# A change to a kernel

A Trainium2 kernel in Tile for eight cores. Each change is traced through the code before it is run; then its result is given, and at the end why.

## The inputs

From the reference program:

~~~python
kernel_name = 'mk_prb_d1_jaxref_r8_591e25'
~~~

The reference program's inputs, by name, type and shape, before any split over the cores:

~~~text
L0_attn_x: bfloat16 [8, 256, 128]
L0_attn_WQ: bfloat16 [16, 8, 128]
L0_attn_WK: bfloat16 [16, 8, 128]
L0_attn_WV: bfloat16 [16, 8, 128]
L0_attn_WO: bfloat16 [128, 128]
L0_attn_gamma: bfloat16 [128]
L0_attn_beta: bfloat16 [128]
L0_ffn_expert_tokens: bfloat16 [8, 128]
L0_ffn_W1: bfloat16 [8, 128, 512]
L0_ffn_b1: bfloat16 [8, 512]
L0_ffn_W2: bfloat16 [8, 512, 512]
L0_ffn_b2: bfloat16 [8, 512]
L0_ffn_W3: bfloat16 [8, 512, 128]
L0_ffn_b3: bfloat16 [8, 128]
~~~

## The kernel

This version passes the check below.

~~~python
import ml_dtypes
import numpy as np
from concourse import mybir
BF = mybir.dt.bfloat16
F32 = mybir.dt.float32
I32 = mybir.dt.int32
U32 = mybir.dt.uint32
ALU = mybir.AluOpType
ACTF = mybir.ActivationFunctionType
AX = mybir.AxisListType
ET = mybir.EngineType
CORES = ("core_a", "core_b", "hbm")
GROUP = [list(range(8))]
B = 8
S = 256
D = 128
H = 512
E = 8
NH = 16
DH = 8
CAP = 96
HC = CAP // 2
PAD = 98
ROUNDS = -(-S // CAP)
EPS = 1e-5
MAGIC = 0x5F3759DF
def input_shard_spec():
    return {
        "L0_attn_x": (CORES, None, None),
        "L0_ffn_W1": (CORES, None, None),
        "L0_ffn_b1": (CORES, None),
        "L0_ffn_W2": (CORES, None, None),
        "L0_ffn_b2": (CORES, None),
        "L0_ffn_W3": (CORES, None, None),
    }
def _consts():
    cols, at = [], {}
    def put(name, a):
        a = np.asarray(a, np.float32)
        at[name] = (sum(c.shape[1] for c in cols), a.shape[1])
        cols.append(a)
    p = np.arange(128)
    perm = np.zeros((128, 128))
    for m in range(64):
        perm[2 * m + 1, 2 * m] = -1.0
        perm[2 * m, 2 * m + 1] = 1.0
    put("perm", perm)
    blk = p[:, None] // DH == p[None, :] // DH
    put("center", np.eye(128) - blk / DH)
    put("slot", (p[:, None] % 32 // 8 == np.arange(4)[None, :]))
    head = p // DH
    decay = 1.0 - 2.0 ** (-5.0 - head.astype(np.float64))
    put("blockdiag", blk * (decay**128)[:, None])
    freq = 10.0 ** (-4.0 * (np.arange(0, DH, 2) / DH))
    ang = np.arange(S)[None, :] * freq[(p % DH) // 2][:, None]
    local = (np.arange(S) % 128)[None, :]
    up = decay[:, None] ** local
    down = decay[:, None] ** (-local)
    early = sum(c.shape[1] for c in cols)
    put("qcos", np.cos(ang) * up)
    put("qsin", np.sin(ang) * up)
    put("kcos", np.cos(ang) * down)
    put("ksin", np.sin(ang) * down)
    return np.concatenate(cols, 1).astype(ml_dtypes.bfloat16), at, early
def kernel(tc, ins, outs):
    nc = tc.nc
    table, at, early = _consts()
    ctab = nc.inline_tensor(table, name="ctab")
    out = outs[0][:, :, :]
    def flat(t):
        return t[(slice(None),) * len(t.shape)].flatten()
    with (
        tc.sbuf_pool(name="const", bufs=1) as cp,
        tc.sbuf_pool(name="work", bufs=1) as wp,
        tc.psum_pool(name="mm", bufs=3) as pmm,
        tc.psum_pool(name="sm", bufs=3) as psm,
        tc.psum_pool(name="acc", bufs=1) as pacc,
        tc.manual_schedule(engines={ET.PE, ET.Activation, ET.DVE, ET.SP}),
    ):
        def mm(name, shape, dt=F32):
            return pmm.tile(shape, dt, name=name, tag="mm")
        def sm(name, shape, dt=F32):
            return psm.tile(shape, dt, name=name, tag="sm")
        x_nat = cp.tile([128, 2, D], BF, name="x_nat")
        nc.sync.dma_start(x_nat[:], ins["L0_attn_x"][0].rearrange("(p t) d -> p t d", t=2))
        et = cp.tile([8, D], BF, name="et")
        nc.scalar.dma_start(et[:], ins["L0_ffn_expert_tokens"][:, :])
        ct = cp.tile([128, early], BF, name="ct")
        nc.sync.dma_start(ct[:], ctab[:, :early])
        wqkv = cp.tile([128, 3, D], BF, name="wqkv")
        for i, n in enumerate(("WQ", "WK", "WV")):
            nc.sync.dma_start(wqkv[:, i, :], flat(ins["L0_attn_" + n]).rearrange("(p d) -> p d", d=D))
        rotab = cp.tile([128, 4, S], BF, name="rotab")
        nc.sync.dma_start(rotab[:], ctab[:, early:].rearrange("p (i s) -> p i s", i=4))
        w1 = cp.tile([128, H], BF, name="w1")
        nc.sync.dma_start(w1[:], ins["L0_ffn_W1"][0])
        w2 = cp.tile([128, 4, H], BF, name="w2")
        nc.sync.dma_start(w2[:], ins["L0_ffn_W2"][0].rearrange("(k p) h -> p k h", p=128))
        w3 = cp.tile([128, 4, D], BF, name="w3")
        nc.sync.dma_start(w3[:], ins["L0_ffn_W3"][0].rearrange("(k p) d -> p k d", p=128))
        wo = cp.tile([128, D], BF, name="wo")
        nc.sync.dma_start(wo[:], ins["L0_attn_WO"][:, :])
        b3 = cp.tile([8, D], BF, name="b3")
        nc.sync.dma_start(b3[:], ins["L0_ffn_b3"][:, :])
        ones = cp.tile([128, 128], BF, name="ones")
        nc.vector.memset(ones[:], 1.0)
        eps = cp.tile([128, 1], F32, name="eps")
        nc.vector.memset(eps[:], EPS)
        ident = cp.tile([128, 128], BF, name="ident")
        nc.gpsimd.affine_select(
            ident[:], ones[:], pattern=[[-1, 128]], compare_op=ALU.is_equal, fill=0.0, base=0, channel_multiplier=1
        )
        cmat = cp.tile([128, 128], BF, name="cmat")
        nc.vector.tensor_scalar(cmat[:], ident[:], 1.0 / D, None, ALU.subtract)
        upper = cp.tile([128, 128], BF, name="upper")
        nc.gpsimd.affine_select(
            upper[:], ones[:], pattern=[[1, 128]], compare_op=ALU.is_ge, fill=0.0, base=0, channel_multiplier=-1
        )
        iota8 = cp.tile([128, 8], BF, name="iota8")
        nc.gpsimd.iota(iota8[:], [[1, 8]], base=0, channel_multiplier=0, allow_small_or_imprecise_dtypes=True)
        iota = cp.tile([128, CAP, E], BF, name="iota")
        nc.gpsimd.iota(iota[:], [[1, CAP], [0, E]], base=1, channel_multiplier=0, allow_small_or_imprecise_dtypes=True)
        rows = cp.tile([10, 128], BF, name="rows")
        nc.gpsimd.dma_start(rows[0:4, :], flat(ins["L0_ffn_b1"]).rearrange("(r c) -> r c", c=128))
        nc.gpsimd.dma_start(rows[4:8, :], flat(ins["L0_ffn_b2"]).rearrange("(r c) -> r c", c=128))
        nc.gpsimd.dma_start(rows[8:9, :], flat(ins["L0_attn_gamma"]).rearrange("(r c) -> r c", c=128))
        nc.gpsimd.dma_start(rows[9:10, :], flat(ins["L0_attn_beta"]).rearrange("(r c) -> r c", c=128))
        dummy = cp.tile([128, 1], F32, name="dummy")
        nc.scalar.activation(dummy[:], eps[:], ACTF.Sqrt)
        def c(name):
            lo, n = at[name]
            return ct[:, lo : lo + n]
        ps_f = [pacc.tile([128, D], F32, name=f"ps_f{t}") for t in range(2)]
        def warm(n):
            for _ in range(n):
                nc.tensor.matmul(ps_f[0][:], ones[:], ones[:], start=True, stop=True, skip_group_check=True)
        warm(16)
        ps_x = sm("ps_x", [128, 2, 128], BF)
        for t in range(2):
            nc.tensor.transpose(ps_x[:, t, :], x_nat[:, t, :], ident[:])
        ps_e = sm("ps_e", [128, 8], BF)
        nc.tensor.transpose(ps_e[:], et[:], ident[0:8, 0:8])
        xT = wp.tile([128, 2, 128], BF, name="xT")
        nc.scalar.copy(xT[:], ps_x[:])
        st = wp.tile([128, 2, 6], F32, name="st")
        mv = wp.tile([128, 2, 2], F32, name="mv")
        nc.vector.bn_stats(st[:, 0, :], x_nat[:, 0, :])
        eT = wp.tile([128, 8], BF, name="eT")
        nc.vector.tensor_copy(eT[:], ps_e[:])
        warm(3)
        ps_ec = sm("ps_ec", [128, 8])
        nc.tensor.matmul(ps_ec[:], cmat[:], eT[:], start=True, stop=True)
        nc.vector.bn_stats(st[:, 1, :], x_nat[:, 1, :])
        ecT = wp.tile([128, 2, 8], BF, name="ecT")
        nc.vector.tensor_copy(ecT[:, 0, :], ps_ec[:])
        nc.vector.tensor_tensor(ecT[:, 1, :], ps_ec[:], ecT[:, 0, :], ALU.subtract)
        for t in range(2):
            nc.vector.bn_aggr(mv[:, t, :], st[:, t, :])
        std = wp.tile([128, 2], F32, name="std")
        nc.scalar.activation(std[:], mv[:, :, 1], ACTF.Sqrt, bias=eps[:])
        nc.scalar.activation(dummy[:], eps[:], ACTF.Gelu)
        warm(5)
        ps_s = sm("ps_s", [128, 2, 8])
        for i in range(2):
            for t in range(2):
                nc.tensor.matmul(
                    ps_s[:, t, :], xT[:, t, :], ecT[:, i, :], start=(i == 0 and t == 0), stop=(i == 1),
                    skip_group_check=True,
                )
        ps_w = mm("ps_w", [128, 2, 256])
        for i in range(2):
            nc.tensor.matmul(ps_w[:, i, 0:128], wqkv[:, i, :], ident[:], start=True, stop=True)
            nc.tensor.matmul(ps_w[:, i, 128:256], wqkv[:, i, :], c("perm"), start=True, stop=True)
        wT = cp.tile([128, 2, 256], BF, name="wT")
        nc.scalar.copy(wT[:], ps_w[:])
        ps_v = sm("ps_v", [128, 128])
        nc.tensor.matmul(ps_v[:], wqkv[:, 2, :], c("center"), start=True, stop=True)
        wvT = cp.tile([128, 128], BF, name="wvT")
        nc.scalar.copy(wvT[:], ps_v[:])
        mx = wp.tile([128, 2, 8], F32, name="mx")
        ix = wp.tile([128, 2, 8], U32, name="ix")
        for t in range(2):
            nc.vector.max(mx[:, t, :], ps_s[:, t, :])
        for t in range(2):
            nc.vector.max_index(ix[:, t, :], mx[:, t, :], ps_s[:, t, :])
        eq = wp.tile([128, 2, 2, 8], BF, name="eq")
        nc.vector.tensor_tensor(
            eq[:],
            iota8[:].unsqueeze(1).unsqueeze(1).to_broadcast([128, 2, 2, 8]),
            ix[:, :, 0:2].unsqueeze(3).to_broadcast([128, 2, 2, 8]),
            ALU.is_equal,
        )
        rstd = wp.tile([128, 2], F32, name="rstd")
        nc.vector.reciprocal(rstd[:], std[:])
        mask = wp.tile([128, 2, 8], BF, name="mask")
        nc.vector.tensor_tensor(mask[:], eq[:, :, 0, :], eq[:, :, 1, :], ALU.add)
        nmr = wp.tile([128, 2], F32, name="nmr")
        nc.vector.scalar_tensor_tensor(nmr[:], mv[:, :, 0], -1.0, rstd[:], ALU.mult, ALU.mult)
        xn = wp.tile([128, 2, D], BF, name="xn")
        for t in range(2):
            nc.scalar.activation(
                xn[:, t, :], x_nat[:, t, :], ACTF.Identity, scale=rstd[:, t : t + 1], bias=nmr[:, t : t + 1]
            )
        warm(3)
        ps_p = sm("ps_p", [128, 2, 8])
        for i in range(2):
            nc.tensor.matmul(
                ps_p[:, 0:2, :], upper[:], eq[:, :, i, :], start=(i == 0), stop=False, skip_group_check=True
            )
        for i in range(2):
            nc.tensor.matmul(
                ps_p[:, 1, :], ones[:], eq[:, 0, i, :], start=False, stop=(i == 1), skip_group_check=True
            )
        val = wp.tile([128, 2, 8], BF, name="val")
        nc.vector.tensor_tensor(val[:], ps_p[:, 0:2, :], mask[:], ALU.mult)
        ps_m = sm("ps_m", [128, 8])
        nc.tensor.matmul(ps_m[:], ones[:], mask[:, 0, :], start=True, stop=False)
        nc.tensor.matmul(ps_m[:], ones[:], mask[:, 1, :], start=False, stop=True)
        warm(4)
        ps_n = sm("ps_n", [128, 2, 128], BF)
        for t in range(2):
            nc.tensor.transpose(ps_n[:, t, :], xn[:, t, :], ident[:])
        xnT = wp.tile([128, S], BF, name="xnT")
        nc.scalar.copy(xnT[:].rearrange("d (p t) -> d t p", t=2), ps_n[:])
        send = {}
        def one_hot(r, vals):
            P = wp.tile([128, 2, CAP, E], BF, name=f"P{r}", tag="P" + "x" * bool(r))
            for t in range(2):
                nc.vector.tensor_tensor(
                    P[:, t, :, :], iota[:], vals[:, t, :].unsqueeze(1).to_broadcast([128, CAP, E]), ALU.is_equal
                )
            return P
        def compact(r, P):
            ps_g = [mm(f"ps_g{r}{h}", [128, HC, E]) for h in range(2)]
            for t in range(2):
                for h in range(2):
                    nc.tensor.matmul(
                        ps_g[h][:], xn[:, t, :], P[:, t, h * HC : (h + 1) * HC, :], start=(t == 0), stop=(t == 1)
                    )
            sd = send[r]
            nc.vector.tensor_copy(sd[:, :, 0:HC].rearrange("p e c -> p c e"), ps_g[0][:])
            nc.scalar.copy(sd[:, :, HC:CAP].rearrange("p e c -> p c e"), ps_g[1][:])
        def dispatch(r):
            recv = wp.tile([128, B, PAD], BF, name=f"recv{r}", tag="recv" + "x" * bool(r))
            with tc.collective(replica_groups=GROUP, shared_outs=[recv[:]], sems=1) as cc:
                n = cc.remote_dma_broadcast_einops(
                    recv[:], send[r][:], remote_sem=cc.sems[0], rearrange="R p S f -> S p R f"
                )
                cc.wait_inc(cc.sems[0], n, acquire=[recv[:]])
            return recv
        P = one_hot(0, val)
        send[0] = wp.tile([128, E, PAD], BF, name="send0")
        nc.gpsimd.memset(send[0][:, :, CAP + 1], 0.0)
        nc.vector.reduce_max(send[0][:, :, CAP], ps_m[:].unsqueeze(1).to_broadcast([128, 8, 8]), axis=AX.X)
        compact(0, P)
        recv = dispatch(0)
        ps_q = mm("ps_q", [128, 2, S])
        for j in range(2):
            nc.tensor.matmul(ps_q[:, j, :], wT[:, 0, j * 128 : j * 128 + 128], xnT[:], start=True, stop=True)
        ps_kk = sm("ps_kk", [128, 2, S])
        for j in range(2):
            nc.tensor.matmul(ps_kk[:, j, :], wT[:, 1, j * 128 : j * 128 + 128], xnT[:], start=True, stop=True)
        ps_vv = sm("ps_vv", [128, 2, 128])
        for t in range(2):
            nc.tensor.matmul(ps_vv[:, t, :], xnT[:, t * 128 : t * 128 + 128], wvT[:], start=True, stop=True)
        ps_r = sm("ps_r", [128, 10], BF)
        nc.tensor.transpose(ps_r[:], rows[:], ident[0:10, 0:10])
        v = wp.tile([128, 2, 128], BF, name="v")
        nc.scalar.copy(v[:], ps_vv[:])
        bcol = cp.tile([128, 10], F32, name="bcol")
        nc.scalar.copy(bcol[:], ps_r[:])
        slot32 = cp.tile([128, 4], F32, name="slot32")
        nc.scalar.copy(slot32[:], c("slot"))
        mT = wp.tile([8, 2, 128], BF, name="mT")
        ps_mt = sm("ps_mt", [8, 2, 128], BF)
        for t in range(2):
            nc.tensor.transpose(ps_mt[:, t, :], mask[:, t, :], ident[:])
        nc.scalar.activation(mT[:], ps_mt[:], ACTF.Copy, scale=0.5)
        warm(16)
        for t in range(2):
            nc.tensor.matmul(ps_f[t][:], ident[:], x_nat[:, t, :], start=True, stop=False, skip_group_check=True)
            nc.tensor.matmul(ps_f[t][:], mT[:, t, :], b3[:], start=False, stop=False, skip_group_check=True)
        prod, rot = {}, {}
        for i, ps in enumerate((ps_q, ps_kk)):
            prod[i] = wp.tile([128, 2, S], BF, name=f"prod{i}")
            nc.vector.tensor_tensor(prod[i][:], ps[:], rotab[:, 2 * i : 2 * i + 2, :], ALU.mult)
        for i in range(2):
            rot[i] = wp.tile([128, S], BF, name=f"rot{i}")
        qT, kT = rot[0], rot[1]
        qm = wp.tile([128, 4, S], BF, name="qm")
        nc.vector.tensor_tensor(qT[:], prod[0][:, 0, :], prod[0][:, 1, :], ALU.add)
        nc.vector.tensor_scalar(qm[:, 0, :], qT[:], slot32[:, 0:1], None, ALU.mult)
        for i in range(2, 4):
            nc.scalar.activation(qm[:, i, :], qT[:], ACTF.Copy, scale=slot32[:, i : i + 1])
        nc.vector.tensor_tensor(kT[:], prod[1][:, 0, :], prod[1][:, 1, :], ALU.add)
        nc.vector.tensor_scalar(qm[:, 1, :], qT[:], slot32[:, 1:2], None, ALU.mult)
        PTs = {}
        def transposed(r, P, evac):
            PT = wp.tile([CAP, E, 2, 128], BF, name=f"PT{r}", tag="PT" + "x" * bool(r))
            for q in range(4):
                pt = mm(f"pt{r}{q}", [CAP, 2, 2, 128], BF)
                for e in range(2):
                    for t in range(2):
                        nc.tensor.transpose(pt[:, e, t, :], P[:, t, :, 2 * q + e], ident[:])
                evac[q](PT[:, 2 * q : 2 * q + 2, :, :], pt[:])
            PTs[r] = PT
        vcopy, acopy = nc.vector.tensor_copy, nc.scalar.copy
        A = wp.tile([128, 2, NH, 128], BF, name="A")
        def scores(t, g):
            ps = sm(f"ps_a{t}{g}", [128, 4, 128])
            nc.tensor.matmul(
                ps[:], kT[32 * g : 32 * g + 32, t * 128 : t * 128 + 128],
                qm[32 * g : 32 * g + 32, :, t * 128 : t * 128 + 128], start=True, stop=True,
            )
            nc.vector.tensor_tensor(
                A[:, t, 4 * g : 4 * g + 4, :], ps[:], upper[:].unsqueeze(1).to_broadcast([128, 4, 128]), ALU.mult
            )
        ktok = wp.tile([128, 128], BF, name="ktok")
        state = wp.tile([128, 128], BF, name="state")
        def state_of_first(step):
            if step == 0:
                ps_k = sm("ps_k", [128, 128], BF)
                nc.tensor.transpose(ps_k[:], kT[:, 0:128], ident[:])
                nc.vector.tensor_copy(ktok[:], ps_k[:])
            else:
                ps_st = sm("ps_st", [128, 128])
                nc.tensor.matmul(ps_st[:], ktok[:], v[:, 0, :], start=True, stop=True)
                nc.vector.tensor_tensor(state[:], ps_st[:], c("blockdiag"), ALU.mult)
        def mlp(r, between=lambda key: None):
            rv = recvs[r]
            x_ = "x" * bool(r)
            h1 = wp.tile([128, 4, 2, 4 * CAP], BF, name=f"h1_{r}", tag="h1" + x_)
            h2 = wp.tile([128, 4, 2, 4 * CAP], BF, name=f"h2_{r}", tag="h2" + x_)
            y = wp.tile([CAP, B, D], BF, name=f"y{r}", tag="y" + x_)
            for h in range(2):
                for m in range(4):
                    ps = mm(f"ps1_{r}{h}{m}", [128, 4 * CAP])
                    nc.tensor.matmul(
                        ps[:], w1[:, m * 128 : m * 128 + 128], rv[:, 4 * h : 4 * h + 4, :CAP], start=True, stop=True
                    )
                    nc.scalar.activation(h1[:, m, h, :], ps[:], ACTF.Gelu, bias=bcol[:, m : m + 1])
                    between((1, h, m))
            for h in range(2):
                for m in range(4):
                    ps = mm(f"ps2_{r}{h}{m}", [128, 4 * CAP])
                    for k in range(4):
                        nc.tensor.matmul(
                            ps[:], w2[:, k, m * 128 : m * 128 + 128], h1[:, k, h, :], start=(k == 0), stop=(k == 3)
                        )
                    nc.scalar.activation(h2[:, m, h, :], ps[:], ACTF.Gelu, bias=bcol[:, 4 + m : 5 + m])
                    between((2, h, m))
            for i, (lo, hi) in enumerate(((0, 4), (4, 6), (6, 8))):
                ps = mm(f"ps3_{r}{i}", [CAP, hi - lo, D])
                for b in range(lo, hi):
                    for k in range(4):
                        nc.tensor.matmul(
                            ps[:, b - lo, :], h2[:, k, b // 4, b % 4 * CAP : (b % 4 + 1) * CAP], w3[:, k, :],
                            start=(k == 0), stop=(k == 3),
                        )
                if i < 2:
                    nc.vector.tensor_scalar(y[:, lo:hi, :], ps[:], 0.5, None, ALU.mult)
                else:
                    nc.scalar.activation(y[:, lo:hi, :], ps[:], ACTF.Copy, scale=0.5)
                between((3, i, 0))
            return y
        def send_back(r, y):
            yr = wp.tile([CAP, E, D], BF, name=f"yr{r}", tag="yr" + "x" * bool(r))
            with tc.collective(replica_groups=GROUP, shared_outs=[yr[:]], sems=1) as cc:
                n = cc.remote_dma_broadcast_einops(
                    yr[:], y[:], remote_sem=cc.sems[0], rearrange="R p S f -> S p R f"
                )
                cc.wait_inc(cc.sems[0], n, acquire=[yr[:]])
            return yr
        recvs = {0: recv}
        def combine(r, yr, last):
            for t in range(2):
                for e in range(E):
                    nc.tensor.matmul(
                        ps_f[t][:], PTs[r][:, e, t, :], yr[:, e, :], start=False,
                        stop=(last and e == E - 1), skip_group_check=True,
                    )
        rn = wp.tile([128, 2, 128], BF, name="rn")
        ps_R = {}
        ss = wp.tile([128, 2, NH], F32, name="ss")
        def retain(t):
            ps = ps_R[t] = sm(f"ps_R{t}", [128, 128])
            if t:
                nc.tensor.matmul(ps[:], qT[:, 128:256], state[:], start=True, stop=False)
            for h in range(NH):
                nc.tensor.matmul(
                    ps[:, 8 * h : 8 * h + 8], A[:, t, h, :], v[:, t, 8 * h : 8 * h + 8],
                    start=(t == 0 and h == 0), stop=(h == NH - 1),
                )
            sq = wp.tile([128, 128], F32, name=f"sq{t}")
            nc.scalar.activation(sq[:], ps[:], ACTF.Square)
            nc.vector.reduce_sum(ss[:, t, :], sq[:].rearrange("p (h u) -> p h u", u=DH), axis=AX.X)
        def normalise():
            ve = wp.tile([128, 2, NH], F32, name="ve")
            nc.vector.tensor_scalar(ve[:], ss[:], 1.0 / DH, EPS, ALU.mult, ALU.add)
            sh = wp.tile([128, 2, NH], I32, name="sh")
            nc.vector.tensor_scalar(sh[:], ve[:].bitcast(I32), 1, None, ALU.logical_shift_right)
            g = wp.tile([128, 2, NH], I32, name="g0")
            nc.vector.tensor_scalar(g[:], sh[:], -1.0, float(MAGIC), ALU.mult, ALU.add)
            cur = g[:].bitcast(F32)
            for i in range(2):
                a = wp.tile([128, 2, NH], F32, name=f"na{i}")
                nc.vector.tensor_tensor(a[:], cur, cur, ALU.mult)
                b = wp.tile([128, 2, NH], F32, name=f"nb{i}")
                nc.vector.scalar_tensor_tensor(b[:], a[:], -0.5, ve[:], ALU.mult, ALU.mult)
                d = wp.tile([128, 2, NH], F32, name=f"nd{i}")
                nc.vector.scalar_tensor_tensor(d[:], b[:], 1.5, cur, ALU.add, ALU.mult)
                cur = d[:]
            for t in range(2):
                nc.vector.tensor_tensor(
                    rn[:, t, :].rearrange("p (h u) -> p h u", u=DH),
                    ps_R[t][:].rearrange("p (h u) -> p h u", u=DH),
                    cur[:, t, :].unsqueeze(2).to_broadcast([128, NH, DH]), ALU.mult,
                )
        rT = wp.tile([128, S], BF, name="rT")
        def turn():
            ps_rt = sm("ps_rt", [128, 2, 128], BF)
            for t in range(2):
                nc.tensor.transpose(ps_rt[:, t, :], rn[:, t, :], ident[:])
            nc.vector.tensor_scalar(
                rT[:], ps_rt[:].rearrange("p t c -> p (t c)"), bcol[:, 8:9], bcol[:, 9:10], ALU.mult, ALU.add
            )
        def project():
            for t in range(2):
                nc.tensor.matmul(ps_f[t][:], rT[:, t : S : 2], wo[:], start=False, stop=False, skip_group_check=True)
        flagi = wp.tile([1, 1], I32, name="flagi")
        nc.vector.reduce_max(flagi[:], recv[0:1, :, CAP], axis=AX.X)
        def between(key):
            steps = {
                (1, 0, 0): lambda: state_of_first(0),
                (1, 0, 2): lambda: (scores(0, 0), state_of_first(1), scores(0, 1)),
                (1, 0, 3): lambda: scores(0, 2),
                (1, 1, 0): lambda: scores(0, 3),
                (1, 1, 2): lambda: scores(1, 0),
                (1, 1, 3): lambda: scores(1, 1),
                (2, 0, 0): lambda: scores(1, 2),
                (2, 0, 1): lambda: scores(1, 3),
                (2, 0, 3): lambda: retain(0),
                (2, 1, 1): lambda: (retain(1), normalise()),
                (3, 0, 0): turn,
                (3, 2, 0): project,
            }
            steps.get(key, lambda: None)()
        y = mlp(0, between)
        transposed(0, P, [vcopy, acopy, vcopy, acopy])
        combine(0, send_back(0, y), True)
        fin = wp.tile([128, 2, D], BF, name="fin")
        allf = wp.tile([128, B, 2 * D], BF, name="allf")
        def finish():
            nc.vector.tensor_copy(fin[:, 0, :], ps_f[0][:])
            nc.scalar.copy(fin[:, 1, :], ps_f[1][:])
            with tc.collective(replica_groups=GROUP, shared_outs=[allf[:]], sems=1) as cc:
                n = cc.remote_dma_broadcast_einops(
                    allf[:], fin[:].rearrange("p t d -> p (t d)"), remote_sem=cc.sems[0], repeat="R p f -> S p R f"
                )
                cc.wait_inc(cc.sems[0], n, acquire=[allf[:]])
            nc.sync.dma_start(out.rearrange("b (p t) d -> p b (t d)", t=2), allf[:])
        finish()
        most_rv = nc.values_load(flagi[0:1, 0:1], min_val=0, max_val=S)
        with tc.If(most_rv > CAP):
            for r in range(1, ROUNDS):
                vr = wp.tile([128, 2, 8], BF, name=f"val{r}", tag="valr")
                nc.vector.tensor_scalar(vr[:], val[:], float(-CAP * r), None, ALU.add)
                Pr = one_hot(r, vr)
                send[r] = wp.tile([128, E, PAD], BF, name=f"send{r}", tag="sendx")
                compact(r, Pr)
                nc.vector.memset(send[r][:, :, CAP:PAD], 0.0)
                recvs[r] = dispatch(r)
                transposed(r, Pr, [vcopy, acopy, vcopy, acopy])
                combine(r, send_back(r, mlp(r)), r == ROUNDS - 1)
            finish()
~~~

## The check

Each version is built for the chip and then run in the instruction-level simulator with its race detector on. The run must end, and the outputs must be finite and agree with the reference within bounds. A version can fail by a data race, a semaphore race, a deadlock, NaN or inf, wrong values, a read of memory that it has not written, or a refusal by the build. The simulator fills memory that was never written with NaN and refuses most reads of bytes that still belong to an earlier tile. Tile gives a tile its slot at its first write; tiles of one tag take their slots in the order in which the code first writes them, while other ready work may be reordered; a deadlock over slots is found when the kernel is built.

## Change 1, to the kernel above

~~~diff
--- before.py
+++ after.py
@@ -20,6 +20,7 @@
 DH = 8
 CAP = 96
 HC = CAP // 2
+NG = CAP // 16
 PAD = 98
 ROUNDS = -(-S // CAP)
 EPS = 1e-5
@@ -74,17 +75,18 @@
         tc.sbuf_pool(name="work", bufs=1) as wp,
         tc.psum_pool(name="mm", bufs=3) as pmm,
         tc.psum_pool(name="sm", bufs=3) as psm,
-        tc.psum_pool(name="acc", bufs=1) as pacc,
-        tc.manual_schedule(engines={ET.PE, ET.Activation, ET.DVE, ET.SP}),
+        tc.psum_pool(name="acc0", bufs=1) as pacc0,
+        tc.psum_pool(name="acc1", bufs=1) as pacc1,
+        tc.manual_schedule(engines={ET.PE, ET.Activation, ET.DVE, ET.SP, ET.Pool}),
     ):
         def mm(name, shape, dt=F32):
             return pmm.tile(shape, dt, name=name, tag="mm")
         def sm(name, shape, dt=F32):
             return psm.tile(shape, dt, name=name, tag="sm")
+        et = cp.tile([8, D], BF, name="et")
+        nc.sync.dma_start(et[:], ins["L0_ffn_expert_tokens"][:, :])
         x_nat = cp.tile([128, 2, D], BF, name="x_nat")
-        nc.sync.dma_start(x_nat[:], ins["L0_attn_x"][0].rearrange("(p t) d -> p t d", t=2))
-        et = cp.tile([8, D], BF, name="et")
-        nc.scalar.dma_start(et[:], ins["L0_ffn_expert_tokens"][:, :])
+        nc.scalar.dma_start(x_nat[:], ins["L0_attn_x"][0].rearrange("(p t) d -> p t d", t=2))
         ct = cp.tile([128, early], BF, name="ct")
         nc.sync.dma_start(ct[:], ctab[:, :early])
         wqkv = cp.tile([128, 3, D], BF, name="wqkv")
@@ -121,52 +123,68 @@
         iota = cp.tile([128, CAP, E], BF, name="iota")
         nc.gpsimd.iota(iota[:], [[1, CAP], [0, E]], base=1, channel_multiplier=0, allow_small_or_imprecise_dtypes=True)
         rows = cp.tile([10, 128], BF, name="rows")
+        dummy = cp.tile([128, 1], F32, name="dummy")
+        nc.scalar.activation(dummy[:], eps[:], ACTF.Gelu)
+        def c(name):
+            lo, n = at[name]
+            return ct[:, lo : lo + n]
+        ps_f = [pacc0.tile([128, D], F32, name="ps_f0"), None]
+        def warm(n):
+            for _ in range(n):
+                nc.tensor.matmul(ps_f[0][:], ones[:], ones[:], start=True, stop=True, skip_group_check=True)
+        def rsqrt(eng, name, var, scale, shape):
+            def new(n, dt=F32):
+                return wp.tile(shape, dt, name=f"{name}_{n}")
+            ve, sh, g = new("ve"), new("sh", I32), new("g", I32)
+            eng.tensor_scalar(ve[:], var, scale, EPS, ALU.mult, ALU.add)
+            eng.tensor_scalar(sh[:], ve[:].bitcast(I32), 1, None, ALU.logical_shift_right)
+            eng.tensor_scalar(g[:], sh[:], -1.0, float(MAGIC), ALU.mult, ALU.add)
+            cur = g[:].bitcast(F32)
+            for i in range(2):
+                a, b, d = new(f"a{i}"), new(f"b{i}"), new(f"d{i}")
+                eng.tensor_tensor(a[:], cur, cur, ALU.mult)
+                eng.tensor_tensor(b[:], a[:], ve[:], ALU.mult)
+                eng.tensor_scalar(b[:], b[:], -0.5, 1.5, ALU.mult, ALU.add)
+                eng.tensor_tensor(d[:], b[:], cur, ALU.mult)
+                cur = d[:]
+            return cur
+        warm(15)
+        ps_e = sm("ps_e", [128, 8], BF)
+        nc.tensor.transpose(ps_e[:], et[:], ident[0:8, 0:8])
+        ps_x = sm("ps_x", [128, 2, 128], BF)
+        for t in range(2):
+            nc.tensor.transpose(ps_x[:, t, :], x_nat[:, t, :], ident[:])
+        xT = wp.tile([128, 2, 128], BF, name="xT")
+        nc.scalar.copy(xT[:], ps_x[:])
+        st = wp.tile([128, 2, 6], F32, name="st")
+        mv = wp.tile([128, 2, 2], F32, name="mv")
+        eT = wp.tile([128, 8], BF, name="eT")
+        nc.vector.tensor_copy(eT[:], ps_e[:])
+        nc.vector.bn_stats(st[:, 0, :], x_nat[:, 0, :])
+        ps_ec = sm("ps_ec", [128, 8])
+        nc.tensor.matmul(ps_ec[:], cmat[:], eT[:], start=True, stop=True)
+        ecT = wp.tile([128, 2, 8], BF, name="ecT")
+        nc.vector.tensor_copy(ecT[:, 0, :], ps_ec[:])
+        nc.vector.tensor_tensor(ecT[:, 1, :], ps_ec[:], ecT[:, 0, :], ALU.subtract)
+        nc.vector.bn_stats(st[:, 1, :], x_nat[:, 1, :])
+        for t in range(2):
+            nc.vector.bn_aggr(mv[:, t, :], st[:, t, :])
+        rstd = rsqrt(nc.gpsimd, "rstd", mv[:, :, 1], 1.0, [128, 2])
+        nmr = wp.tile([128, 2], F32, name="nmr")
+        nc.gpsimd.tensor_tensor(nmr[:], mv[:, :, 0], rstd, ALU.mult)
+        nc.gpsimd.tensor_scalar(nmr[:], nmr[:], -1.0, None, ALU.mult)
+        warm(3)
+        ps_s = sm("ps_s", [128, 2, 8])
+        for i in range(2):
+            for t in range(2):
+                nc.tensor.matmul(
+                    ps_s[:, t, :], xT[:, t, :], ecT[:, i, :], start=(i == 0 and t == 0), stop=(i == 1),
+                    skip_group_check=True,
+                )
         nc.gpsimd.dma_start(rows[0:4, :], flat(ins["L0_ffn_b1"]).rearrange("(r c) -> r c", c=128))
         nc.gpsimd.dma_start(rows[4:8, :], flat(ins["L0_ffn_b2"]).rearrange("(r c) -> r c", c=128))
         nc.gpsimd.dma_start(rows[8:9, :], flat(ins["L0_attn_gamma"]).rearrange("(r c) -> r c", c=128))
         nc.gpsimd.dma_start(rows[9:10, :], flat(ins["L0_attn_beta"]).rearrange("(r c) -> r c", c=128))
-        dummy = cp.tile([128, 1], F32, name="dummy")
-        nc.scalar.activation(dummy[:], eps[:], ACTF.Sqrt)
-        def c(name):
-            lo, n = at[name]
-            return ct[:, lo : lo + n]
-        ps_f = [pacc.tile([128, D], F32, name=f"ps_f{t}") for t in range(2)]
-        def warm(n):
-            for _ in range(n):
-                nc.tensor.matmul(ps_f[0][:], ones[:], ones[:], start=True, stop=True, skip_group_check=True)
-        warm(16)
-        ps_x = sm("ps_x", [128, 2, 128], BF)
-        for t in range(2):
-            nc.tensor.transpose(ps_x[:, t, :], x_nat[:, t, :], ident[:])
-        ps_e = sm("ps_e", [128, 8], BF)
-        nc.tensor.transpose(ps_e[:], et[:], ident[0:8, 0:8])
-        xT = wp.tile([128, 2, 128], BF, name="xT")
-        nc.scalar.copy(xT[:], ps_x[:])
-        st = wp.tile([128, 2, 6], F32, name="st")
-        mv = wp.tile([128, 2, 2], F32, name="mv")
-        nc.vector.bn_stats(st[:, 0, :], x_nat[:, 0, :])
-        eT = wp.tile([128, 8], BF, name="eT")
-        nc.vector.tensor_copy(eT[:], ps_e[:])
-        warm(3)
-        ps_ec = sm("ps_ec", [128, 8])
-        nc.tensor.matmul(ps_ec[:], cmat[:], eT[:], start=True, stop=True)
-        nc.vector.bn_stats(st[:, 1, :], x_nat[:, 1, :])
-        ecT = wp.tile([128, 2, 8], BF, name="ecT")
-        nc.vector.tensor_copy(ecT[:, 0, :], ps_ec[:])
-        nc.vector.tensor_tensor(ecT[:, 1, :], ps_ec[:], ecT[:, 0, :], ALU.subtract)
-        for t in range(2):
-            nc.vector.bn_aggr(mv[:, t, :], st[:, t, :])
-        std = wp.tile([128, 2], F32, name="std")
-        nc.scalar.activation(std[:], mv[:, :, 1], ACTF.Sqrt, bias=eps[:])
-        nc.scalar.activation(dummy[:], eps[:], ACTF.Gelu)
-        warm(5)
-        ps_s = sm("ps_s", [128, 2, 8])
-        for i in range(2):
-            for t in range(2):
-                nc.tensor.matmul(
-                    ps_s[:, t, :], xT[:, t, :], ecT[:, i, :], start=(i == 0 and t == 0), stop=(i == 1),
-                    skip_group_check=True,
-                )
         ps_w = mm("ps_w", [128, 2, 256])
         for i in range(2):
             nc.tensor.matmul(ps_w[:, i, 0:128], wqkv[:, i, :], ident[:], start=True, stop=True)
@@ -177,6 +195,8 @@
         nc.tensor.matmul(ps_v[:], wqkv[:, 2, :], c("center"), start=True, stop=True)
         wvT = cp.tile([128, 128], BF, name="wvT")
         nc.scalar.copy(wvT[:], ps_v[:])
+        slot32 = cp.tile([128, 4], F32, name="slot32")
+        nc.gpsimd.tensor_copy(slot32[:], c("slot"))
         mx = wp.tile([128, 2, 8], F32, name="mx")
         ix = wp.tile([128, 2, 8], U32, name="ix")
         for t in range(2):
@@ -190,12 +210,8 @@
             ix[:, :, 0:2].unsqueeze(3).to_broadcast([128, 2, 2, 8]),
             ALU.is_equal,
         )
-        rstd = wp.tile([128, 2], F32, name="rstd")
-        nc.vector.reciprocal(rstd[:], std[:])
         mask = wp.tile([128, 2, 8], BF, name="mask")
         nc.vector.tensor_tensor(mask[:], eq[:, :, 0, :], eq[:, :, 1, :], ALU.add)
-        nmr = wp.tile([128, 2], F32, name="nmr")
-        nc.vector.scalar_tensor_tensor(nmr[:], mv[:, :, 0], -1.0, rstd[:], ALU.mult, ALU.mult)
         xn = wp.tile([128, 2, D], BF, name="xn")
         for t in range(2):
             nc.scalar.activation(
@@ -248,6 +264,17 @@
                 )
                 cc.wait_inc(cc.sems[0], n, acquire=[recv[:]])
             return recv
+        PTs = {}
+        def transposed(r, P, i, evac):
+            if r not in PTs:
+                PTs[r] = wp.tile([128, NG, 2, 128], BF, name=f"PT{r}", tag="PT" + "x" * bool(r))
+            pt = pacc1.tile([128, 2, 2, 128], BF, name=f"pt{r}{i}", tag="acc1") if r == 0 else mm(f"pt{r}{i}", [128, 2, 2, 128], BF)
+            for j in range(2):
+                for t in range(2):
+                    nc.tensor.transpose(
+                        pt[:, j, t, :], P[:, t, (i + j) * 16 : (i + j + 1) * 16, :].rearrange("p c e -> p e c"), ident[:]
+                    )
+            evac(PTs[r][:, i : i + 2, :, :], pt[:])
         P = one_hot(0, val)
         send[0] = wp.tile([128, E, PAD], BF, name="send0")
         nc.gpsimd.memset(send[0][:, :, CAP + 1], 0.0)
@@ -260,51 +287,41 @@
         ps_kk = sm("ps_kk", [128, 2, S])
         for j in range(2):
             nc.tensor.matmul(ps_kk[:, j, :], wT[:, 1, j * 128 : j * 128 + 128], xnT[:], start=True, stop=True)
+        kraw = wp.tile([128, 2, S], BF, name="kraw")
+        nc.scalar.copy(kraw[:], ps_kk[:])
         ps_vv = sm("ps_vv", [128, 2, 128])
         for t in range(2):
             nc.tensor.matmul(ps_vv[:, t, :], xnT[:, t * 128 : t * 128 + 128], wvT[:], start=True, stop=True)
+        v = wp.tile([128, 2, 128], BF, name="v")
+        nc.scalar.copy(v[:], ps_vv[:])
         ps_r = sm("ps_r", [128, 10], BF)
         nc.tensor.transpose(ps_r[:], rows[:], ident[0:10, 0:10])
-        v = wp.tile([128, 2, 128], BF, name="v")
-        nc.scalar.copy(v[:], ps_vv[:])
         bcol = cp.tile([128, 10], F32, name="bcol")
         nc.scalar.copy(bcol[:], ps_r[:])
-        slot32 = cp.tile([128, 4], F32, name="slot32")
-        nc.scalar.copy(slot32[:], c("slot"))
         mT = wp.tile([8, 2, 128], BF, name="mT")
         ps_mt = sm("ps_mt", [8, 2, 128], BF)
         for t in range(2):
             nc.tensor.transpose(ps_mt[:, t, :], mask[:, t, :], ident[:])
         nc.scalar.activation(mT[:], ps_mt[:], ACTF.Copy, scale=0.5)
-        warm(16)
-        for t in range(2):
+        warm(6)
+        def residual(t):
+            if t == 1:
+                ps_f[1] = pacc1.tile([128, D], F32, name="ps_f1", tag="acc1")
             nc.tensor.matmul(ps_f[t][:], ident[:], x_nat[:, t, :], start=True, stop=False, skip_group_check=True)
             nc.tensor.matmul(ps_f[t][:], mT[:, t, :], b3[:], start=False, stop=False, skip_group_check=True)
         prod, rot = {}, {}
-        for i, ps in enumerate((ps_q, ps_kk)):
+        for i, src in enumerate((ps_q, kraw)):
             prod[i] = wp.tile([128, 2, S], BF, name=f"prod{i}")
-            nc.vector.tensor_tensor(prod[i][:], ps[:], rotab[:, 2 * i : 2 * i + 2, :], ALU.mult)
+            nc.vector.tensor_tensor(prod[i][:], src[:], rotab[:, 2 * i : 2 * i + 2, :], ALU.mult)
         for i in range(2):
             rot[i] = wp.tile([128, S], BF, name=f"rot{i}")
         qT, kT = rot[0], rot[1]
         qm = wp.tile([128, 4, S], BF, name="qm")
         nc.vector.tensor_tensor(qT[:], prod[0][:, 0, :], prod[0][:, 1, :], ALU.add)
-        nc.vector.tensor_scalar(qm[:, 0, :], qT[:], slot32[:, 0:1], None, ALU.mult)
-        for i in range(2, 4):
-            nc.scalar.activation(qm[:, i, :], qT[:], ACTF.Copy, scale=slot32[:, i : i + 1])
         nc.vector.tensor_tensor(kT[:], prod[1][:, 0, :], prod[1][:, 1, :], ALU.add)
-        nc.vector.tensor_scalar(qm[:, 1, :], qT[:], slot32[:, 1:2], None, ALU.mult)
-        PTs = {}
-        def transposed(r, P, evac):
-            PT = wp.tile([CAP, E, 2, 128], BF, name=f"PT{r}", tag="PT" + "x" * bool(r))
-            for q in range(4):
-                pt = mm(f"pt{r}{q}", [CAP, 2, 2, 128], BF)
-                for e in range(2):
-                    for t in range(2):
-                        nc.tensor.transpose(pt[:, e, t, :], P[:, t, :, 2 * q + e], ident[:])
-                evac[q](PT[:, 2 * q : 2 * q + 2, :, :], pt[:])
-            PTs[r] = PT
-        vcopy, acopy = nc.vector.tensor_copy, nc.scalar.copy
+        nc.scalar.activation(qm[:, 3, :], qT[:], ACTF.Copy, scale=slot32[:, 3:4])
+        for i in range(3):
+            nc.vector.tensor_scalar(qm[:, i, :], qT[:], slot32[:, i : i + 1], None, ALU.mult)
         A = wp.tile([128, 2, NH, 128], BF, name="A")
         def scores(t, g):
             ps = sm(f"ps_a{t}{g}", [128, 4, 128])
@@ -329,55 +346,57 @@
         def mlp(r, between=lambda key: None):
             rv = recvs[r]
             x_ = "x" * bool(r)
-            h1 = wp.tile([128, 4, 2, 4 * CAP], BF, name=f"h1_{r}", tag="h1" + x_)
-            h2 = wp.tile([128, 4, 2, 4 * CAP], BF, name=f"h2_{r}", tag="h2" + x_)
-            y = wp.tile([CAP, B, D], BF, name=f"y{r}", tag="y" + x_)
+            h1 = wp.tile([128, 4, 2, B, HC], BF, name=f"h1_{r}", tag="h1" + x_)
+            h2 = wp.tile([128, 4, 2, B, HC], BF, name=f"h2_{r}", tag="h2" + x_)
+            y = wp.tile([128, NG, D], BF, name=f"y{r}", tag="y" + x_)
             for h in range(2):
                 for m in range(4):
-                    ps = mm(f"ps1_{r}{h}{m}", [128, 4 * CAP])
+                    ps = mm(f"ps1_{r}{h}{m}", [128, B, HC])
                     nc.tensor.matmul(
-                        ps[:], w1[:, m * 128 : m * 128 + 128], rv[:, 4 * h : 4 * h + 4, :CAP], start=True, stop=True
+                        ps[:], w1[:, m * 128 : m * 128 + 128], rv[:, :, h * HC : (h + 1) * HC], start=True, stop=True
                     )
-                    nc.scalar.activation(h1[:, m, h, :], ps[:], ACTF.Gelu, bias=bcol[:, m : m + 1])
+                    nc.scalar.activation(h1[:, m, h, :, :], ps[:], ACTF.Gelu, bias=bcol[:, m : m + 1])
                     between((1, h, m))
             for h in range(2):
                 for m in range(4):
-                    ps = mm(f"ps2_{r}{h}{m}", [128, 4 * CAP])
+                    ps = mm(f"ps2_{r}{h}{m}", [128, B, HC])
                     for k in range(4):
                         nc.tensor.matmul(
-                            ps[:], w2[:, k, m * 128 : m * 128 + 128], h1[:, k, h, :], start=(k == 0), stop=(k == 3)
+                            ps[:], w2[:, k, m * 128 : m * 128 + 128], h1[:, k, h, :, :], start=(k == 0), stop=(k == 3)
                         )
-                    nc.scalar.activation(h2[:, m, h, :], ps[:], ACTF.Gelu, bias=bcol[:, 4 + m : 5 + m])
+                    nc.scalar.activation(h2[:, m, h, :, :], ps[:], ACTF.Gelu, bias=bcol[:, 4 + m : 5 + m])
                     between((2, h, m))
-            for i, (lo, hi) in enumerate(((0, 4), (4, 6), (6, 8))):
-                ps = mm(f"ps3_{r}{i}", [CAP, hi - lo, D])
-                for b in range(lo, hi):
+            for n, (lo, hi) in enumerate(((0, 3), (3, 5), (5, 6))):
+                ps = mm(f"ps3_{r}{n}", [128, hi - lo, D])
+                for i in range(lo, hi):
+                    g = i % 3
                     for k in range(4):
                         nc.tensor.matmul(
-                            ps[:, b - lo, :], h2[:, k, b // 4, b % 4 * CAP : (b % 4 + 1) * CAP], w3[:, k, :],
+                            ps[:, i - lo, :], h2[:, k, i // 3, :, 16 * g : 16 * g + 16], w3[:, k, :],
                             start=(k == 0), stop=(k == 3),
                         )
-                if i < 2:
+                if n < 2:
                     nc.vector.tensor_scalar(y[:, lo:hi, :], ps[:], 0.5, None, ALU.mult)
                 else:
                     nc.scalar.activation(y[:, lo:hi, :], ps[:], ACTF.Copy, scale=0.5)
-                between((3, i, 0))
+                between((3, n, 0))
             return y
         def send_back(r, y):
-            yr = wp.tile([CAP, E, D], BF, name=f"yr{r}", tag="yr" + "x" * bool(r))
+            yr = wp.tile([128, NG * D], BF, name=f"yr{r}", tag="yr" + "x" * bool(r))
             with tc.collective(replica_groups=GROUP, shared_outs=[yr[:]], sems=1) as cc:
                 n = cc.remote_dma_broadcast_einops(
-                    yr[:], y[:], remote_sem=cc.sems[0], rearrange="R p S f -> S p R f"
+                    yr[:], y[:].rearrange("p i d -> p (i d)"), remote_sem=cc.sems[0],
+                    rearrange="R (S c) f -> S (R c) f", sizes={"c": 16},
                 )
                 cc.wait_inc(cc.sems[0], n, acquire=[yr[:]])
             return yr
         recvs = {0: recv}
         def combine(r, yr, last):
             for t in range(2):
-                for e in range(E):
+                for i in range(NG):
                     nc.tensor.matmul(
-                        ps_f[t][:], PTs[r][:, e, t, :], yr[:, e, :], start=False,
-                        stop=(last and e == E - 1), skip_group_check=True,
+                        ps_f[t][:], PTs[r][:, i, t, :], yr[:, i * D : (i + 1) * D], start=False,
+                        stop=(last and i == NG - 1), skip_group_check=True,
                     )
         rn = wp.tile([128, 2, 128], BF, name="rn")
         ps_R = {}
@@ -395,27 +414,17 @@
             nc.scalar.activation(sq[:], ps[:], ACTF.Square)
             nc.vector.reduce_sum(ss[:, t, :], sq[:].rearrange("p (h u) -> p h u", u=DH), axis=AX.X)
         def normalise():
-            ve = wp.tile([128, 2, NH], F32, name="ve")
-            nc.vector.tensor_scalar(ve[:], ss[:], 1.0 / DH, EPS, ALU.mult, ALU.add)
-            sh = wp.tile([128, 2, NH], I32, name="sh")
-            nc.vector.tensor_scalar(sh[:], ve[:].bitcast(I32), 1, None, ALU.logical_shift_right)
-            g = wp.tile([128, 2, NH], I32, name="g0")
-            nc.vector.tensor_scalar(g[:], sh[:], -1.0, float(MAGIC), ALU.mult, ALU.add)
-            cur = g[:].bitcast(F32)
-            for i in range(2):
-                a = wp.tile([128, 2, NH], F32, name=f"na{i}")
-                nc.vector.tensor_tensor(a[:], cur, cur, ALU.mult)
-                b = wp.tile([128, 2, NH], F32, name=f"nb{i}")
-                nc.vector.scalar_tensor_tensor(b[:], a[:], -0.5, ve[:], ALU.mult, ALU.mult)
-                d = wp.tile([128, 2, NH], F32, name=f"nd{i}")
-                nc.vector.scalar_tensor_tensor(d[:], b[:], 1.5, cur, ALU.add, ALU.mult)
-                cur = d[:]
+            cur = rsqrt(nc.gpsimd, "gn", ss[:], 1.0 / DH, [128, 2, NH])
             for t in range(2):
                 nc.vector.tensor_tensor(
                     rn[:, t, :].rearrange("p (h u) -> p h u", u=DH),
                     ps_R[t][:].rearrange("p (h u) -> p h u", u=DH),
                     cur[:, t, :].unsqueeze(2).to_broadcast([128, NH, DH]), ALU.mult,
                 )
+        def warm_up(n):
+            ps = mm("ps_warm", [128, 128])
+            for _ in range(n):
+                nc.tensor.matmul(ps[:], ones[:], ones[:], start=True, stop=True)
         rT = wp.tile([128, S], BF, name="rT")
         def turn():
             ps_rt = sm("ps_rt", [128, 2, 128], BF)
@@ -432,21 +441,23 @@
         def between(key):
             steps = {
                 (1, 0, 0): lambda: state_of_first(0),
-                (1, 0, 2): lambda: (scores(0, 0), state_of_first(1), scores(0, 1)),
-                (1, 0, 3): lambda: scores(0, 2),
-                (1, 1, 0): lambda: scores(0, 3),
-                (1, 1, 2): lambda: scores(1, 0),
-                (1, 1, 3): lambda: scores(1, 1),
-                (2, 0, 0): lambda: scores(1, 2),
-                (2, 0, 1): lambda: scores(1, 3),
-                (2, 0, 3): lambda: retain(0),
+                (1, 0, 2): lambda: scores(0, 0),
+                (1, 0, 3): lambda: (scores(0, 1), state_of_first(1)),
+                (1, 1, 0): lambda: scores(0, 2),
+                (1, 1, 2): lambda: scores(0, 3),
+                (1, 1, 3): lambda: scores(1, 0),
+                (2, 0, 0): lambda: (scores(1, 1), transposed(0, P, 0, nc.scalar.copy)),
+                (2, 0, 1): lambda: scores(1, 2),
+                (2, 0, 2): lambda: (scores(1, 3), transposed(0, P, 2, nc.scalar.copy)),
+                (2, 0, 3): lambda: (retain(0), residual(0)),
+                (2, 1, 0): lambda: transposed(0, P, 4, nc.scalar.copy),
                 (2, 1, 1): lambda: (retain(1), normalise()),
+                (2, 1, 2): lambda: residual(1),
                 (3, 0, 0): turn,
-                (3, 2, 0): project,
+                (3, 2, 0): lambda: (project(), warm_up(16)),
             }
             steps.get(key, lambda: None)()
         y = mlp(0, between)
-        transposed(0, P, [vcopy, acopy, vcopy, acopy])
         combine(0, send_back(0, y), True)
         fin = wp.tile([128, 2, D], BF, name="fin")
         allf = wp.tile([128, B, 2 * D], BF, name="allf")
@@ -470,6 +481,7 @@
                 compact(r, Pr)
                 nc.vector.memset(send[r][:, :, CAP:PAD], 0.0)
                 recvs[r] = dispatch(r)
-                transposed(r, Pr, [vcopy, acopy, vcopy, acopy])
+                for i in range(0, NG, 2):
+                    transposed(r, Pr, i, nc.vector.tensor_copy)
                 combine(r, send_back(r, mlp(r)), r == ROUNDS - 1)
             finish()
~~~

### Trace

1. Hunks in order.
 - `NG = CAP // 16` is 6.
 - Pools `acc0` and `acc1` replace `acc`; Pool joins the manual schedule.
 - `et` moves to the SP queue and `x_nat` to the ACT queue.
 - The Sqrt path becomes `rsqrt(nc.gpsimd, ...)`; the `rows` DMAs come later; warm counts change.
 - `ps_e` and `ps_x` swap in tag `sm`.
 - `slot32` is filled by Pool.
 - `transposed` uses [128, 2, 2, 128] tiles of tag `acc1`, grouped by 16 slots.
 - `kraw` is new; `residual(t)` is split, with `ps_f1` under tag `acc1`.
 - `qm` moves between engines.
 - `mlp`, `send_back` and `combine` take a 16-slot layout.
 - `normalise` runs on Pool, `warm_up` is added, and `between` is rescheduled.
 - The `If` loop calls `transposed` three times.

2. PSUM space. `mm` has 3 banks and `sm` 3. `acc0` has one tag (`ps_f0`) and `acc1` one tag. That is 8 banks of 2 KiB. Largest tiles: `ps1` is 8·48·4 = 1536 bytes, `ps3` is 3·128·4 = 1536, `pt` is 512·2 = 1024. Each fits one bank.

3. Does the `acc1` tag deadlock with one slot? First writes in code order: pt00 at key (2,0,0), pt02 at (2,0,2), pt04 at (2,1,0), `ps_f1` at (2,1,2). Each `pt` has one reader, `evac(PTs[r][:, i : i + 2, :, :], pt[:])` with `nc.scalar.copy`, issued in the same call. PE waits at pt02 for an ACT copy that stands after ps2 Gelus whose matmuls PE already issued, so nothing circles. `ps_f1` waits for the pt04 copy at (2,1,0), with one more Gelu between. For r > 0 the tile comes from `mm`, so `ps_f1` stays live into the conditional. The slot order holds.

4. Does anything use `ps_f[1]` while it is `None`? `warm` uses only `ps_f[0]`. `residual(1)` assigns at (2,1,2); `project` runs at (3,2,0), `combine` and `finish` later. `ps_f[0]` gets `start=True` in `residual(0)` at (2,0,3), after the last `warm(6)` in PE order. The Trainium skill's PSUM page says `first_mm` clears the bank's written bits and later matmuls add where bits are set, so warm data is overwritten and project and combine accumulate. The bf16 transposes, which clear bits too, hit the `acc1` bank before `ps_f1` starts there. Nothing disturbs these sums.

5. `sm` rotation, if the tiles are freed in the order of their first writes: e0, x1, ec2, s0, v1, p2, m0, n1, kk2, vv0, r1, mt2. ps_s waits for the `eT` copy, which PE needs for ps_ec anyway. ps_v waits for `xT` on ACT. ps_vv then waits for the reduce into `send[0]`, which DVE reaches after `val` and `one_hot`. ps_mt waits for ps_kk, whose reader is now `nc.scalar.copy(kraw[:], ps_kk[:])`; ACT reaches it after the compact copy and before `mT`. Later `ps_R[0]`, from (2,0,3), and `ps_R[1]`, from (2,1,1), hold two slots to `normalise`; `scores(1, 3)` is earlier, at (2,0,2), and `ps_rt` comes afterwards. The rotation always has a reader to free it.

6. `mm` rotation: w0, g1, g2, q0, then ps1_000 on 1, ps1_001 on 2, ps1_002 on 0. ps1_002 waits for `prod[0]`, which DVE runs before `flagi`. At the end, ps3_0..2 and then `ps_warm`, which waits only for the first `y` evacuation. `ps_warm` has no reader and every matmul has `start=True, stop=True`, so nothing unwritten is read.

7. Data before use on moved engines. Pool order: masks, iotas, rsqrt on `mv`, `nmr`, `rows` DMAs, `slot32`, the `send0` memset, dispatch, later the `gn` rsqrt, then send back. `mv` comes from DVE `bn_aggr`, which needs only `x_nat`. `rows` is first read at `ps_r`. `slot32` is written before `qm`. If dispatch waits on Pool, its work needs only `send[0]`, whose compact copies on DVE and ACT depend on `nmr`, earlier on Pool. The `gn` chain needs `ss` from `retain`, which needs no later Pool step. No cycle forms.

8. Are the Pool operands legal? `mv`, `ss`, `ct` and all temporaries are SBUF; `rn`, which reads `ps_R`, stays on DVE. The remaining question is `eng.tensor_scalar(sh[:], ve[:].bitcast(I32), 1, None, ALU.logical_shift_right)` on Pool. The Trainium skill does not say whether Pool accepts a 32-bit shift. The old fused `scalar_tensor_tensor` is split into plain forms. This is the open build risk, and no printed line settles it.
 Each temporary stays in its partitions from one Pool instruction to the next, so the warning about different Q7 cores in the GPSIMD page does not bite.

9. Values of rsqrt. b = a·ve, then b·(-0.5)+1.5, then times cur: the Newton step, twice. `ve = var*1.0 + EPS` matches the old sqrt with bias `eps`. `nmr` is mean·rstd, then ·(-1). `rstd` is now an access pattern, and `rstd[:, t : t + 1]` still slices it. The names `rstd_*` and `gn_*` differ, so temporaries do not share slots.

10. The new slot layout. `h1` for half h takes `rv[:, :, h * HC : (h + 1) * HC]`, shape [128, 8, 48], N = 384. In ps3, i=0: half 0, columns 0..15; i=4: half 1, g=1, columns 16..31 of the half, slots 64..79 = 16·4; i=5: g=2, slots 80..95. So y partition is 16·b + c for slot 16·i + c. `R (S c) f -> S (R c) f` with c=16 moves partitions 16S..16S+15 of expert core R to partitions 16R..16R+15 on core S. The transpose reads slots (i+j)·16 as `p e c`, so PT partition is 16·e + c. `combine` multiplies `PTs[r][:, i, t, :]` by columns i·128..i·128+127. All indices agree, and i = 0, 2, 4 with j = 0, 1 fill all six groups. `yr` is covered by eight cores of 16 partitions. The handling of `sizes=` is in unseen lines.

11. Stationary operands with two free dims: h2 as 8 runs of 16 at step 48, and P as 8 by 16 with steps 1 and 8. Partitions come from dim 0 only, and later dims stay inside the row, as the SBUF page requires. The transposed output has 128 unit-step bf16 columns, an even run, so the pairwise write rule of PSUM holds. Whether the builder's transpose accepts a 3-D input is not shown.

12. Remaining scheduling. `state_of_first(1)` at (1,0,3) follows step 0 at (1,0,0); `retain(1)` reads `state` at (2,1,1). `scores(0,3)` at (1,1,2) precedes `retain(0)`; `scores(1,3)` precedes `retain(1)`. `qm` rows 0 to 3 are all written: ACT writes 3, DVE 0 to 2. `eps` still feeds the Gelu dummy. SBUF adds `kraw` (1 KiB) but shrinks PT, y and yr.

13. Weighing: no race, cycle or wrong index follows from the printed lines. The riskiest access is the repartitioned `yr`, closed by the matching `p e c` order in `transposed`. The leftover risk is a build refusal, chiefly over the Pool shift and less over the 3-D transpose input. The forecast is a pass.

Verdict before the run: it passes the check (chance of passing: 77 in 100).

### Result

The version was refused by the build.

~~~text
AssertionError: tensor_scalar on nc.gpsimd: op0=logical_shift_right and op1=bypass must each be one of bypass, add, subtract, mult, max, min, is_equal, is_gt, is_ge, is_le, is_lt, the Pool engine's TENSOR_SCALAR op set (neuron-cc: NCC_IXCG966 "Instruction engine check failed (Pool)"; a bit-vector op pair is a Vector-engine-only form there, NCC_IBIR766). not_equal and the bit-vector ops run on nc.vector.tensor_scalar; divide, pow, mod and abs_max on neither engine's tensor_scalar
~~~

## Trying a fix

Step 8 named this risk. The refused `op0=logical_shift_right` is the `sh` line of `rsqrt`, called with `nc.gpsimd` for `rstd` and `gn`; its `op1=bypass` is the second op, which the call leaves out. The message sends bit-vector ops to `nc.vector.tensor_scalar`. The other Pool `tensor_scalar` lines use only allowed ops.

~~~diff
--- before.py
+++ after.py
@@ -138,5 +138,5 @@
             ve, sh, g = new("ve"), new("sh", I32), new("g", I32)
             eng.tensor_scalar(ve[:], var, scale, EPS, ALU.mult, ALU.add)
-            eng.tensor_scalar(sh[:], ve[:].bitcast(I32), 1, None, ALU.logical_shift_right)
+            nc.vector.tensor_scalar(sh[:], ve[:].bitcast(I32), 1, None, ALU.logical_shift_right)
             eng.tensor_scalar(g[:], sh[:], -1.0, float(MAGIC), ALU.mult, ALU.add)
             cur = g[:].bitcast(F32)
~~~

The one shift line serves both calls, so no bit-vector op stays on Pool. DVE now waits for `ve` from Pool, and Pool waits for `sh`. At `rstd`, `ve` needs only earlier DVE work; at `gn`, `ss` comes from `retain`, so neither handoff closes a cycle. No memory is added. The remaining risk is a refusal that this one hid, over the 3-D transpose input or `sizes=`. Chance of passing: 82 in 100.

The patched version was refused by the build.

~~~text
AssertionError: matmul: the stationary operand (lhsT) lowers to [[1536, 128], [1, 8], [8, 16]], which must be a [K, M] pattern with exactly one free dimension (got 3 dims including the partition dim); slice or rearrange lhsT so its free dims merge (the compiler back end: "RHS AP can only have one free dimension")
~~~

### A second try, on top of the first

The Pool shift is gone; a second refusal that it hid now shows. In `[[1536, 128], [1, 8], [8, 16]]`, 1536 is 2·96·8, the row of `P`. `transposed` passes 16 slots as `p e c`: experts step 1, slots step 8. These two free dims cannot merge, and the message wants exactly one. The change's 16-slot grouping set this off; the old slice `2 * q + e` had one. The ps3 `lhsT` has the same slip: `h2[:, k, i // 3, :, 16 * g : 16 * g + 16]` steps 48 over 8, then 1 over 16. Both operands need each group's 128 columns at one single step, in the order 16·e + c or 16·b + c that `send_back` fixes. So `P` and `iota` are stored by group, and the ps1 Gelu writes `h1` by group, which `h2` inherits.

~~~diff
--- before.py
+++ after.py
@@ -121,6 +121,8 @@
         iota8 = cp.tile([128, 8], BF, name="iota8")
         nc.gpsimd.iota(iota8[:], [[1, 8]], base=0, channel_multiplier=0, allow_small_or_imprecise_dtypes=True)
-        iota = cp.tile([128, CAP, E], BF, name="iota")
-        nc.gpsimd.iota(iota[:], [[1, CAP], [0, E]], base=1, channel_multiplier=0, allow_small_or_imprecise_dtypes=True)
+        iota = cp.tile([128, NG, E, 16], BF, name="iota")
+        nc.gpsimd.iota(
+            iota[:], [[16, NG], [0, E], [1, 16]], base=1, channel_multiplier=0, allow_small_or_imprecise_dtypes=True
+        )
         rows = cp.tile([10, 128], BF, name="rows")
         dummy = cp.tile([128, 1], F32, name="dummy")
@@ -241,20 +243,21 @@
         send = {}
         def one_hot(r, vals):
-            P = wp.tile([128, 2, CAP, E], BF, name=f"P{r}", tag="P" + "x" * bool(r))
+            P = wp.tile([128, 2, NG, E, 16], BF, name=f"P{r}", tag="P" + "x" * bool(r))
             for t in range(2):
                 nc.vector.tensor_tensor(
-                    P[:, t, :, :], iota[:], vals[:, t, :].unsqueeze(1).to_broadcast([128, CAP, E]), ALU.is_equal
+                    P[:, t, :, :, :], iota[:],
+                    vals[:, t, :].unsqueeze(1).unsqueeze(3).to_broadcast([128, NG, E, 16]), ALU.is_equal
                 )
             return P
         def compact(r, P):
-            ps_g = [mm(f"ps_g{r}{h}", [128, HC, E]) for h in range(2)]
+            ps_g = [mm(f"ps_g{r}{h}", [128, 3, E, 16]) for h in range(2)]
             for t in range(2):
                 for h in range(2):
                     nc.tensor.matmul(
-                        ps_g[h][:], xn[:, t, :], P[:, t, h * HC : (h + 1) * HC, :], start=(t == 0), stop=(t == 1)
+                        ps_g[h][:], xn[:, t, :], P[:, t, 3 * h : 3 * h + 3, :, :], start=(t == 0), stop=(t == 1)
                     )
             sd = send[r]
-            nc.vector.tensor_copy(sd[:, :, 0:HC].rearrange("p e c -> p c e"), ps_g[0][:])
-            nc.scalar.copy(sd[:, :, HC:CAP].rearrange("p e c -> p c e"), ps_g[1][:])
+            nc.vector.tensor_copy(sd[:, :, 0:HC].rearrange("p e (g c) -> p g e c", c=16), ps_g[0][:])
+            nc.scalar.copy(sd[:, :, HC:CAP].rearrange("p e (g c) -> p g e c", c=16), ps_g[1][:])
         def dispatch(r):
             recv = wp.tile([128, B, PAD], BF, name=f"recv{r}", tag="recv" + "x" * bool(r))
@@ -273,5 +276,5 @@
                 for t in range(2):
                     nc.tensor.transpose(
-                        pt[:, j, t, :], P[:, t, (i + j) * 16 : (i + j + 1) * 16, :].rearrange("p c e -> p e c"), ident[:]
+                        pt[:, j, t, :], P[:, t, i + j, :, :].rearrange("p e c -> p (e c)"), ident[:]
                     )
             evac(PTs[r][:, i : i + 2, :, :], pt[:])
@@ -347,6 +350,6 @@
             rv = recvs[r]
             x_ = "x" * bool(r)
-            h1 = wp.tile([128, 4, 2, B, HC], BF, name=f"h1_{r}", tag="h1" + x_)
-            h2 = wp.tile([128, 4, 2, B, HC], BF, name=f"h2_{r}", tag="h2" + x_)
+            h1 = wp.tile([128, 4, NG, B, 16], BF, name=f"h1_{r}", tag="h1" + x_)
+            h2 = wp.tile([128, 4, NG, B, 16], BF, name=f"h2_{r}", tag="h2" + x_)
             y = wp.tile([128, NG, D], BF, name=f"y{r}", tag="y" + x_)
             for h in range(2):
@@ -356,22 +359,27 @@
                         ps[:], w1[:, m * 128 : m * 128 + 128], rv[:, :, h * HC : (h + 1) * HC], start=True, stop=True
                     )
-                    nc.scalar.activation(h1[:, m, h, :, :], ps[:], ACTF.Gelu, bias=bcol[:, m : m + 1])
+                    nc.scalar.activation(
+                        h1[:, m, 3 * h : 3 * h + 3, :, :], ps[:].rearrange("p b (g c) -> p g b c", c=16),
+                        ACTF.Gelu, bias=bcol[:, m : m + 1],
+                    )
                     between((1, h, m))
             for h in range(2):
                 for m in range(4):
-                    ps = mm(f"ps2_{r}{h}{m}", [128, B, HC])
+                    ps = mm(f"ps2_{r}{h}{m}", [128, 3, B, 16])
                     for k in range(4):
                         nc.tensor.matmul(
-                            ps[:], w2[:, k, m * 128 : m * 128 + 128], h1[:, k, h, :, :], start=(k == 0), stop=(k == 3)
+                            ps[:], w2[:, k, m * 128 : m * 128 + 128], h1[:, k, 3 * h : 3 * h + 3, :, :],
+                            start=(k == 0), stop=(k == 3),
                         )
-                    nc.scalar.activation(h2[:, m, h, :, :], ps[:], ACTF.Gelu, bias=bcol[:, 4 + m : 5 + m])
+                    nc.scalar.activation(
+                        h2[:, m, 3 * h : 3 * h + 3, :, :], ps[:], ACTF.Gelu, bias=bcol[:, 4 + m : 5 + m]
+                    )
                     between((2, h, m))
             for n, (lo, hi) in enumerate(((0, 3), (3, 5), (5, 6))):
                 ps = mm(f"ps3_{r}{n}", [128, hi - lo, D])
                 for i in range(lo, hi):
-                    g = i % 3
                     for k in range(4):
                         nc.tensor.matmul(
-                            ps[:, i - lo, :], h2[:, k, i // 3, :, 16 * g : 16 * g + 16], w3[:, k, :],
+                            ps[:, i - lo, :], h2[:, k, i, :, :].rearrange("p b c -> p (b c)"), w3[:, k, :],
                             start=(k == 0), stop=(k == 3),
                         )
~~~

Each group of `P` and `h2` is now 128 contiguous elements, so both stationary operands have one free dim. Element counts and the 1536-byte PSUM tiles are unchanged. `sd` still receives slots in order, and PT and `y` keep the partition order that `yr` expects. The broadcasts and copies use at most three free dims, as `eq` already does. The open risks are the `sizes=` argument and the partition split in `send_back`, neither of which has yet been run. Chance of passing: 76 in 100.

The patched version passed the check.

The run confirms both mends in the simulator; the patched version was not run on a chip. It cures both faults for the check. `rsqrt` gives up being all Pool: in each of its two calls the Vector engine reads `ve` and computes `sh`, which Pool then reads. The 16-slot exchange is kept, and its `sizes=` passed too. The refusal's numbers belong to `P`.

## Why change 1 failed

By the first message, a `tensor_scalar` on Pool may use only the ops of Pool's `tensor_scalar` set. By the second, a stationary operand is a partition dim and one free dim. Before the change, the only shift stood in `normalise` on `nc.vector`. The slice `P[:, t, :, 2 * q + e]` had the single step 8, and the `h2` slice was one run of 96 columns.

On a chip. The build refuses this version, so no program exists and nothing reaches a chip.

The trace in hindsight. Step 8 quoted the exact shift line and rightly called it the open build risk; step 13 went wrong when it forecast a pass over that risk. The printed code offered a warning: in the passing kernel the shift runs on `nc.vector`, and the compute on Pool is limited to `affine_select`, `iota` and `memset`.

Step 11 had both strided stationary operands in view, with their steps and counts. It tested them against the partition rule, which they keep, but that rule does not limit the number of free dims. It left the 3-D transpose input open, and the second run refused that input's pattern. Step 13 carried over only the transpose, though the same limit bears on the `h2` slice. Step 10's indices agree, and the patched version keeps that order of slots and partitions.

Two details of the trace are false, though neither bears on the refusals. Step 2 names 1536 bytes as the largest PSUM tiles, but `ps_w`, `ps_q`, `ps_kk` and the `ps_a` tiles take 2048 bytes, exactly one bank, so its conclusion that each fits still holds. Step 3 puts one Gelu between the pt04 copy and `ps_f1`; in code order there are two, at (2,1,1) and (2,1,2), and the Square of `retain(1)`, which does not change the slot order.

To carry over. When a helper that took its instructions from `nc.vector` is given `nc.gpsimd`, check each ALU op of its `tensor_scalar` lines against Pool's `tensor_scalar` set, since there a bit-vector op such as a shift is allowed only on the Vector engine. When a stationary operand or a transpose input is regrouped, check also that its free dims merge into one step and count.
